# A change to a kernel

A Trainium2 kernel in raw Bass for eight cores. Each change is traced through the code before it is run; then its result is given, and at the end why.

## The inputs

The reference program's inputs, by name, type and shape, before any split over the cores:

~~~text
x: float32 [8, 512, 256]
ctx_1024: float32 [8, 1024, 256]
mask_BxSxS2_if1: int32 [8, 512, 1024]
L0_xattn_w_q: float32 [256, 256]
L0_xattn_b_q: float32 [256]
L0_xattn_w_k: float32 [256, 256]
L0_xattn_b_k: float32 [256]
L0_xattn_w_v: float32 [256, 256]
L0_xattn_b_v: float32 [256]
L0_xattn_w_o: float32 [256, 256]
L0_xattn_b_o: float32 [256]
L0_ffn_w_gate: float32 [704, 256]
L0_ffn_w_up: float32 [704, 256]
L0_ffn_w_down: float32 [256, 704]
~~~

## The kernel

This version passes the check below. Parts that the changes do not touch are left out, as marked.

~~~python
import numpy as np
def build(nc, io):
    from concourse import mybir
    from contextlib import ExitStack
    f32, bf16, i32 = mybir.dt.float32, mybir.dt.bfloat16, mybir.dt.int32
    ALU, ACT, AX = mybir.AluOpType, mybir.ActivationFunctionType, mybir.AxisListType
    P = 128
    D = io["b_v"].shape[1]
    TT = io["x"].shape[0] * io["x"].shape[2] // D
    S = TT * P
    S2 = io["mask"].shape[2] // 2
    H, DK = 16, 16
    KT = S2 // P
    DC = D // P
    HM = P // DK
    MT = H // HM
    PAR = 2
    GH = P // 32
    HALVES = 2
    QUARTERS = 4
    TH = TT // HALVES
    SH = S // HALVES
    G = HALVES * MT
    SETS = G * KT
    RING = 6
    NPROB = 3
    BLK = 16
    I = io["w_gate_up"].shape[2] // DC
    IK = io["w_down"].shape[1] // D
    IP = IK * P
    FINE = ((0, 256), (256, 256), (512, I - 512))
    WIDE = ((0, 3 * P), (3 * P, I - 3 * P))
    EPS = 1e-5
    NEG = -1e9
    ROOM = 40.0
    SCALE = DK ** -0.5
    MAGIC = 1.5 * 2.0 ** 22
    UNIT = 1.5 * 2.0 ** 22
    QSTEPS = 9
    UNTIE = 1.0 - 2.0 ** -22
    WPIECE = 704
    NWP = DC * 2 * I // WPIECE
    DPIECE = IK * D // 2
    WARM = 6
    BANKM = 7
    EARLY = {17: [("op", 0)], 18: [("op", 1)], 22: [("tq", 0)], 23: [("tq", 1)], 25: [("gu", 0, 0)], 27: [("gu", 0, 1)], 29: [("gu", 0, 2)]}
    FLAG_AT = 24
    LOOKS = {3: 0, 4: 1, 5: 2, 6: 3}
    SQUARES = {1: 0, 2: 1}
    AHEAD = {2: 2, 3: 3}
    def pieces(again, t):
        return FINE if again or t == 0 else WIDE
    TAIL = [(("gu", 1, 0), (4, 5)), (("op", 2), (AHEAD[2],)), (("op", 3), (AHEAD[3],)), (("gu", 1, 1), (0, 1)),
            (("th", 0, 0), (7,)), (("th", 0, 1), (6,)), (("th", 0, 2), (7,)), (("dn", 0), (6,)), (("tq", 2), (2,)), (("tq", 3), (3,)),
            (("gu", 2, 0), (4, 5)), (("gu", 2, 1), (0, 1)), (("gu", 3, 0), (2, 3)), (("th", 1, 0), (7,)), (("th", 1, 1), (6,)),
            (("dn", 1), (4,)), (("gu", 3, 1), (6, 7)), (("th", 2, 0), (5,)), (("th", 2, 1), (0,)), (("dn", 2), (1,)),
            (("th", 3, 0), (2,)), (("th", 3, 1), (3,)), (("dn", 3), (4,))]
    BY_ACT = [("gu", 1, 0), ("less", 2), ("op", 2), ("less", 3), ("op", 3), ("gu", 1, 1), ("th", 0, 0), ("th", 0, 1), ("th", 0, 2),
              ("absx", 2), ("absx", 3), ("dn", 0), ("tq", 2), ("tq", 3), ("abs", 1, 0, 2), ("gu", 2, 0), ("gu", 2, 1),
              ("gu", 3, 0), ("th", 1, 0), ("th", 1, 1), ("abs", 2, 0, 2), ("abs", 3, 0, 1), ("dn", 1), ("gu", 3, 1), ("th", 2, 0), ("th", 2, 1),
              ("abs", 3, 1, 2), ("dn", 2), ("th", 3, 0), ("th", 3, 1), ("dn", 3)]
    BY_POOL = [(0, 0), (0, 1), (0, 2), (1, 0), (1, 1), (2, 0), (2, 1), (3, 0)]
    BY_DVE = [(3, 1)]
    ADDED = [0, 1, 2]
    ABS = [st[1:] for st in BY_ACT if st[0] == "abs"]
    FIRST = [st for t in sorted(EARLY) for st in EARLY[t]]
    REDO = [st for t in range(TT) for st in [("op", t), ("tq", t)] + [("gu", t, ch) for ch in range(len(FINE))] + [("th", t, 0), ("th", t, 1), ("dn", t)]]
    F_STEPS = [(0,) + st for st in FIRST] + [(0,) + st for st, _ in TAIL] + [(1,) + st for st in REDO]
    FI = {st: k for k, st in enumerate(F_STEPS)}
    F_BANKS = [(BANKM,)] * len(FIRST) + [b for _, b in TAIL] + [(k % 8,) for k in range(len(REDO))]
    EARLIER = [[max((j for j in range(k) if b in F_BANKS[j]), default=None) for b in F_BANKS[k]] for k in range(len(F_STEPS))]
    GUS = [st for st in F_STEPS if st[1] == "gu"]
    WIDES = [st for st in GUS if len(F_BANKS[FI[st]]) == 2]
    DONE = len(FIRST) + len(TAIL)
    LAST = (0, "dn", 3)
    def chunks_in(st):
        if st[0]:
            return ((0, 1), (2,))[st[3]]
        return (st[3],)
    def blocks_in(st):
        if st[0]:
            return ((0, 1, 2, 3), (4, 5))[st[3]]
        if st[2] == 0:
            return (2 * st[3], 2 * st[3] + 1)
        return ((0, 1, 2), (3, 4, 5))[st[3]]
    with ExitStack() as ctx:
        def sb(name, shape, dt=f32):
            return ctx.enter_context(nc.sbuf_tensor(name, shape, dt))
        def pb(name, shape, dt=f32):
            return ctx.enter_context(nc.psum_tensor(name, shape, dt))
        def sem(name):
            return ctx.enter_context(nc.semaphore(name))
# ... lines 93 to 111 left out
        bsh = sb("bsh", [P, HALVES, MT, 2])
        v_aug = sb("v_aug", [P, KT, H, DK + 1])
        prob = sb("prob", [P, NPROB, GH, 512])
        oT, oden, oc = sb("oT", [P, 512]), sb("oden", [P, 16]), sb("oc", [P, SH])
        on = sb("on", [P, MT, S])
# ... lines 117 to 119 left out
        g_max, g_den = sb("g_max", [P, 2]), sb("g_den", [P, 2])
        g_v = mask_in[:, 0:2, :].rearrange("p t s -> p (t s)").bitcast(f32).rearrange("p (k e) -> p k e", k=KT)
        x2, xq = sb("x2", [P, TT, D]), sb("xq", [P, TT, D])
        y = xn
# ... lines 124 to 132 left out
        score = pb("score", [P, RING, 512])
        o_ps, bankM = pb("o_ps", [P, 512]), pb("bankM", [P, 512])
        def f_bank_of(k, n=0):
            u = F_BANKS[k][n]
            return score[:, u, :] if u < RING else (o_ps, bankM)[u - RING][:]
        x_loaded = [sem(f"x_loaded{u}") for u in range(HALVES)]
        ctx_loaded = [sem(f"ctx_loaded{u}") for u in range(3)]
# ... lines 140 to 147 left out
        xt_filled, xt_kept = sem("xt_filled"), sem("xt_kept")
        k_filled, k_kept, k_squared = sem("k_filled"), sem("k_kept"), sem("k_squared")
        q_filled, q_squared, q1_squared, qz_ready = (sem(n) for n in ("q_filled", "q_squared", "q1_squared", "qz_ready"))
        k1_filled, k1_kept, k1_squared, xt1_kept = sem("k1_filled"), sem("k1_kept"), sem("k1_squared"), sem("xt1_kept")
        n_filled, n_taken, diag_ready, b_filled, b_ready = (sem(n) for n in ("n_filled", "n_taken", "diag_ready", "b_filled", "b_ready"))
        v_filled, v_taken = sem("v_filled"), sem("v_taken")
        qk_done, exp_done, pv_done, o_free, o_norm = (sem(n) for n in ("qk_done", "exp_done", "pv_done", "o_free", "o_norm"))
        wgu_ready, wd_ready, w_rounded, w_scaled = (sem(n) for n in ("wgu_ready", "wd_ready", "w_rounded", "w_scaled"))
        mask_seen, flagcol_ready, fl_filled, flag_ready = (sem(n) for n in ("mask_seen", "flagcol_ready", "fl_filled", "flag_ready"))
# ... lines 157 to 166 left out
        def f_freed(eng, k):
            gu = F_STEPS[k][1] == "gu"
            eng.wait_ge(f_taken if gu else f_copied, sum((st[1] == "gu") == gu for st in F_STEPS[:k + 1]))
        def piece(k):
            if k < NWP:
                n, lo, raw, dst = WPIECE, k * WPIECE, wgu_raw, wguT[:].rearrange("p c n -> p (c n)")
                b = lo // BLK
            else:
                n, lo, raw, dst = DPIECE, (k - NWP) * DPIECE, wd_raw, wdT[:].rearrange("p k n -> p (k n)")
                b = (NWP * WPIECE + lo) // BLK
            return b, n // BLK, raw[:, lo:lo + n], dst[:, lo:lo + n]
        def blocks_of(ap):
            return ap.rearrange("p (k e) -> p k e", e=BLK)
        def each(ap):
            return ap.unsqueeze(2).to_broadcast([P, ap.shape[1], BLK])
        def v_bank(kt):
            if kt < 2:
                return score[:, 4 + kt, 0:D]
            return bankM[:, D * (kt % 2):D * (kt % 2 + 1)]
        def stand(eng):
            eng.sem_inc(passed, 1)
        def alone(eng, s, value):
            eng.wait_ge(s, value)
            stand(eng)
        def flag_of(eng):
            alone(eng, flag_ready, 1)
            return eng.value_load(flag_word[0:1, 0:1], min_val=0, max_val=1)
        @block.sync
        def _(sp):
            def load(dst, src, s):
                sp.dma_start(dst, src).then_inc(s, 16)
# ... lines 198 to 206 left out
            def load_gate_up(u):
                cols = slice(DC * I * u, DC * I * (u + 1))
                load(wgu_raw[:, cols], io["w_gate_up"][u], wgu_loaded[u])
# ... lines 210 to 217 left out
            for t in range(TT):
                if t in ADDED:
                    sp.wait_ge(y_added, t + 1)
                else:
                    f_freed(sp, FI[(0, "dn", t)])
                sp.dma_start(out[:, t, :], y[:, t, :]).then_inc(y_stored, 16)
# ... lines 224 to 226 left out
            with sp.If(flag > 0):
                alone(sp, pv_done, SETS)
                for t in range(TT):
                    alone(sp, g_kept, H * t + 1)
# ... lines 231 to 253 left out
            def inv_std(var, out, added, ready, n):
                nc.gpsimd.tensor_scalar(out, var, EPS, None, ALU.add).then_inc(added, 1)
                pool.wait_ge(added, n + 1)
                nc.gpsimd.tensor_tensor(out, out, neghalf[:].to_broadcast([P, out.shape[1]]), ALU.pow).then_inc(ready, 1)
            def scale_weight(k):
                b, nb, raw, _ = piece(k)
                pool.wait_ge(w_rounded, k + 1)
                nc.gpsimd.tensor_tensor(blocks_of(raw), blocks_of(raw), each(wsc[:, b:b + nb]), ALU.mult).then_inc(w_scaled, 1)
# ... lines 262 to 273 left out
            def factors(u):
                ts = slice(TH * u, TH * u + TH)
                pool.wait_ge(mv2_ready, TH * u + TH)
                inv_std(mv2[:, ts, 1], rstd2[:, ts], eps2_added, rstd2_ready, u)
                pool.wait_ge(rstd2_ready, u + 1)
                nc.gpsimd.tensor_tensor(rscale[:, ts, :], rfac[:].unsqueeze(1).to_broadcast([P, TH, 2]),
                                        rstd2[:, ts].unsqueeze(2).to_broadcast([P, TH, 2]), ALU.mult).then_inc(rscale_ready, 1)
            def scaled_back(n):
                t, ch = BY_POOL[n]
                lo, width = pieces(0, t)[ch]
                hi = lo + width
                v, sc = hid[:, t, lo:hi], qsc[:, t, (D + lo) // BLK:(D + hi) // BLK]
                pool.wait_ge(h_rounded, n + 1)
                nc.gpsimd.tensor_tensor(blocks_of(v), blocks_of(v), each(sc), ALU.mult).then_inc(hq_made, 1)
# ... lines 288 to 292 left out
            def add_residual(t):
                f_freed(pool, FI[(0, "dn", t)])
                nc.gpsimd.tensor_tensor(y[:, t, :], y[:, t, :], x2[:, t, :], ALU.add).then_inc(y_added, 1)
# ... lines 296 to 309 left out
        def _(act):
            act.wait_ge(ones_ready, 1)
            nc.scalar.activation(primed[:], ones[:], ACT.Exp)
            def keep_k1(n, lo, src):
                act.wait_ge(k1_filled, n)
                nc.scalar.activation(kT[:, 1, lo:lo + 256], src, ACT.Identity, bias=bk[:, 1:2]).then_inc(k1_kept, 1)
            def square_k(m, lo, n, ready):
                nc.scalar.activation(ksq[:, m, lo:lo + n], kT[:, m, lo:lo + n], ACT.Square).then_inc(ready, 1)
            def look(t):
                act.wait_ge(mask_loaded[t // 2], 16)
                nc.scalar.activation(mask_in[:, t, :].bitcast(f32), mask_in[:, t, :], ACT.Relu, scale=-1.0, bias=1.0,
                                     accum_out=zeros[:, t:t + 1]).then_inc(mask_seen, 1)
            def less_mean(t):
                act.wait_ge(neg_made, t - TH + 1)
                bank = f_bank_of(FI[(0, "op", t)])
                nc.scalar.activation(xq[:, t, :], bank[:, 0:D], ACT.Identity, bias=negmean[:, t:t + 1]).then_inc(xc_ready, 1)
            def evac(st):
# ... lines 327 to 329 left out
                if wide:
                    act.wait_ge(gate_filled, WIDES.index(st) + 1)
                else:
                    act.wait_ge(f_filled, k + 1)
                if kind == "op":
                    if st[0] == 0:
                        act.wait_ge(neg_made, t - TH + 1)
                    nc.scalar.copy(x2[:, t, :], bank[:, 0:D]).then_inc(f_copied, 1)
                elif kind == "dn":
                    nc.scalar.copy(y[:, t, :], bank[:, 0:D]).then_inc(f_copied, 1)
                elif kind == "tq":
                    nc.scalar.copy(xqT[:, t], bank[:, 0:D].rearrange("p (c s) -> p c s", c=DC)).then_inc(f_copied, 1)
                elif kind == "gu":
                    o, n = pieces(st[0], t)[st[3]]
                    if wide:
                        ins = nc.scalar.activation(hid[:, t, o:o + n], bank[:, 0:n], ACT.Silu)
                    else:
                        ins = nc.scalar.activation(hid[:, t, o:o + n], bank[:, 0:n], ACT.Tanh, scale=0.5)
                    ins.then_inc(f_tanh, 1)
                else:
                    js = blocks_in(st)
                    nc.scalar.copy(hqT[:, t, js[0]:js[-1] + 1, :].rearrange("p k t -> p (k t)"), bank[:, 0:P * len(js)]).then_inc(f_copied, 1)
            def magnitude(t, first, end):
                act.wait_ge(h_scaled, ABS.index((t, first, end)) + 1)
                lo, hi = WIDE[first][0], sum(WIDE[end - 1])
                nc.scalar.activation(fm[:, t % 2, lo:hi], hid[:, t, lo:hi], ACT.Abs, scale=2.0 ** 22).then_inc(h_abs, 1)
            def magnitude_x(t):
                act.wait_ge(x_scaled, t - TH + 1)
                nc.scalar.activation(fx[:, t - TH, :], xq[:, t, :], ACT.Abs, scale=2.0 ** 22).then_inc(x_abs, 1)
            act.wait_ge(k_kept, 1)
            square_k(0, 0, 256, k_squared)
            keep_k1(1, 0, score[:, 1, 0:256])
            act.wait_ge(k_kept, 2)
            square_k(0, 256, 256, k_squared)
            keep_k1(2, 256, score[:, 3, 0:256])
            act.wait_ge(k_kept, 3)
            square_k(0, 512, 256, k_squared)
            act.wait_ge(k_kept, 4)
            square_k(0, 768, 256, k_squared)
            act.wait_ge(xt_filled, 1)
            nc.scalar.copy(xT[:, 0].rearrange("p c s -> p (c s)"), bankM[:]).then_inc(xt_kept, 1)
            keep_k1(3, 512, score[:, 1, 0:256])
            act.wait_ge(q_filled, 1)
# ... lines 373 to 375 left out
            keep_k1(4, 768, score[:, 3, 0:256])
            for s in range(2 * SETS):
                t, p = divmod(s, 2)
                g, kt = divmod(t, KT)
                hf, m = divmod(g, MT)
                act.wait_ge(qk_done, s + 1)
                if s % (2 * KT) == 0:
                    act.wait_ge(b_ready, min(g + 1, 3))
                if t >= NPROB:
                    act.wait_ge(pv_done, t - NPROB + 1)
                u = 2 * (s % (RING // 2))
                nc.scalar.activation(prob[:, t % NPROB, 2 * p:2 * p + 2, :], score[:, u:u + 2, :], ACT.Exp, scale=SCALE,
                                     bias=bsh[:, hf, m, p:p + 1]).then_inc(exp_done, 1)
                if p == 1:
                    for st in EARLY.get(t, []):
# ... lines 391 to 394 left out
                    if t in SQUARES:
                        act.wait_ge(k1_kept, 2 + 2 * SQUARES[t])
                        square_k(1, 512 * SQUARES[t], 512, k1_squared)
            for st in BY_ACT:
                if st[0] == "abs":
                    magnitude(*st[1:])
                elif st[0] == "absx":
                    magnitude_x(st[1])
                elif st[0] == "less":
                    less_mean(st[1])
                else:
                    evac((0,) + st)
            flag = flag_of(act)
# ... lines 408 to 418 left out
        def _(dve):
            count = [0]
            rounded_to = [0] * (NWP + 2)
            def link(ins):
                count[0] += 1
                ins.then_inc(dve_chain, 1)
                dve.wait_ge(dve_chain, count[0])
# ... lines 426 to 443 left out
            def rounded(tiles, ready, lag=0):
                done = [0] * len(tiles)
                for step in range(QSTEPS + lag * (len(tiles) - 1)):
                    for i, (v, sc, rs, m, pre) in enumerate(tiles):
                        k = step - lag * i
                        if 0 <= k < QSTEPS:
# ... lines 450 to 452 left out
                            if k == QSTEPS - 1:
                                ins.then_inc(ready, 1)
                            else:
                                count[0] += 1
                                done[i] = count[0]
                                ins.then_inc(dve_chain, 1)
            def weight(ks, first, end):
                for step in range(first, end):
                    for k in ks:
                        b, nb, raw, dst = piece(k)
                        if step == 0:
                            dve.wait_ge(wgu_loaded[k // 2] if k < NWP else wd_loaded, 16)
                        elif step == QSTEPS - 1:
                            dve.wait_ge(w_scaled, k + 1)
                        else:
                            dve.wait_ge(dve_chain, rounded_to[k])
                        if step == QSTEPS - 1:
                            nc.vector.transpose(dst, raw).then_inc(wgu_ready if k < NWP else wd_ready, 1)
                            continue
                        ins = round_stage(step, raw, wsc[:, b:b + nb], wrs[:, b:b + nb], qm[:, k % 2, 0:raw.shape[1]], (1.0 / 6.0, UNTIE))
                        if step == QSTEPS - 2:
                            ins.then_inc(w_rounded, 1)
                        else:
                            count[0] += 1
                            rounded_to[k] = count[0]
                            ins.then_inc(dve_chain, 1)
            def moments(u):
                dve.wait_ge(x_loaded[u], 16)
                for t in (2 * u, 2 * u + 1):
                    ins = nc.vector.bn_stats(stat[:, t, :], xres[:, t, :])
                link(ins)
                for t in (2 * u, 2 * u + 1):
                    ins = nc.vector.bn_aggr(mv[:, t, :], stat[:, t, :])
                ins.then_inc(mv_ready, 1)
            def scaled(u):
                dve.wait_ge(mv_ready, u + 1)
                dve.wait_ge(rstd_ready, u + 1)
                for t in (2 * u, 2 * u + 1):
                    nc.vector.tensor_scalar(xn[:, t, :], xres[:, t, :], mv[:, t, 0:1], rstd[:, t:t + 1],
                                            ALU.subtract, ALU.mult).then_inc(xn_ready, 1)
            def keep_k(n, lo, src):
                dve.wait_ge(k_filled, n)
                nc.vector.tensor_scalar(kT[:, 0, lo:lo + src.shape[1]], src, bk[:, 0:1], None, ALU.add).then_inc(k_kept, 1)
            def masked(hf, m, bank):
                dve.wait_ge(q_filled, hf + 1)
                src = bank.unsqueeze(1).to_broadcast([P, PAR, SH])
                nc.vector.scalar_tensor_tensor(qz[:, m, hf], src, bq[:, m:m + 1], pm[:].unsqueeze(2).to_broadcast([P, PAR, SH]),
                                               ALU.add, ALU.mult).then_inc(qz_ready, 1)
            def square_q1(m):
                dve.wait_ge(qz_ready, 2 + m + 1)
                link(nc.vector.tensor_tensor(qsq[:, 1, m, :], qz[:, m, 1, 0, :], qz[:, m, 1, 1, :], ALU.add))
                nc.vector.tensor_tensor(qsq[:, 1, m, :], qsq[:, 1, m, :], qsq[:, 1, m, :], ALU.mult).then_inc(q1_squared, 1)
            def peak_k(n, m, half, bank):
                dve.wait_ge(n_filled, n)
                nc.vector.tensor_reduce(pk[:, m, half:half + 1], bank[0:HM, :], AX.X, ALU.max).then_inc(n_taken, 1)
            def peak_q(n, hf, bank):
                dve.wait_ge(n_filled, n)
                nc.vector.tensor_reduce(pq[:, hf, :], bank[0:HM, :].rearrange("p (m q) -> p m q", m=MT), AX.X, ALU.max).then_inc(n_taken, 1)
            def spread(hf, ms, n):
                dve.wait_ge(n_taken, n)
                for m in ms:
                    link(nc.vector.scalar_tensor_tensor(bound[:, hf, m:m + 1], pk[:, m, 0:1], pk[:, m, 1:2], pq[:, hf, m:m + 1],
                                                        ALU.max, ALU.add))
                for m in ms:
                    ins = nc.vector.tensor_scalar(diag[:, hf, m, :], ident[0:HM, 0:HM], bound[:, hf, m:m + 1], -0.5 * SCALE,
                                                  ALU.mult, ALU.mult)
                ins.then_inc(diag_ready, 1)
            def shifts(n, hf, ms, bank):
                dve.wait_ge(b_filled, n)
                src = bank[:, 0:HM * len(ms)].rearrange("p (e h) -> p e h", h=4)
                nc.vector.tensor_reduce(bsh[:, hf, ms[0]:ms[-1] + 1, :].rearrange("p m e -> p (m e)"), src, AX.X, ALU.min).then_inc(b_ready, 1)
            def keep_v(kt):
                if kt == 0:
                    dve.wait_ge(bv_loaded, 16)
                    dve.wait_ge(vones_ready, 1)
                dve.wait_ge(v_filled, kt + 1)
                bank = v_bank(kt)
                nc.vector.tensor_tensor(v_aug[:, kt, :, 0:DK], bank.rearrange("p (h e) -> p h e", e=DK),
                                        bv[:].rearrange("p (h e) -> p h e", e=DK), ALU.add).then_inc(v_taken, 1)
            def flag_inputs():
                dve.wait_ge(mask_seen, TT)
                link(nc.vector.tensor_reduce(flags[:, 0:1], zeros[:], AX.X, ALU.max))
                dve.wait_ge(b_ready, 3)
                link(nc.vector.tensor_reduce(flags[:, 1:2], bsh[:].rearrange("p f m e -> p (f m e)"), AX.X, ALU.min))
                link(nc.vector.tensor_scalar(flags[:, 2:3], flags[:, 0:1], 0.0, None, ALU.is_le))
                link(nc.vector.tensor_scalar(flags[:, 3:4], flags[:, 1:2], -ROOM, None, ALU.is_ge))
                link(nc.vector.tensor_tensor(flagcol[:], flags[:, 2:3], flags[:, 3:4], ALU.mult))
                nc.vector.tensor_scalar(flagcol[:], flagcol[:], -1.0, 1.0, ALU.mult, ALU.add).then_inc(flagcol_ready, 1)
            def flag_out():
                dve.wait_ge(fl_filled, 1)
                link(nc.vector.tensor_scalar(flag_word[:, 0:1], bankM[0:1, 0:1], 0.5, None, ALU.is_gt))
                nc.vector.tensor_copy(flag_word[:, 1:2], flag_word[:, 0:1]).then_inc(flag_ready, 1)
            def o_step(g):
                hf, m = divmod(g, MT)
                dve.wait_ge(pv_done, KT * (g + 1))
                link(nc.vector.transpose(oT[:], o_ps[:]))
                dve.sem_inc(o_free, 1)
                t1 = oT[:].rearrange("p (c r) -> p c r", r=32)
                link(nc.vector.reciprocal(oden[:].unsqueeze(2), t1[:, :, DK:DK + 1]))
                link(nc.vector.tensor_tensor(oc[:].rearrange("p (c a d) -> p a c d", a=PAR, d=DK),
                                             oT[:].rearrange("p (a c r) -> p a c r", a=PAR, r=32)[:, :, :, 0:DK],
                                             oden[:].rearrange("p (a c) -> p a c", a=PAR).unsqueeze(3).to_broadcast([P, PAR, SH // 32, DK]),
                                             ALU.mult))
                nc.vector.transpose(on[:, m, SH * hf:SH * (hf + 1)], oc[:]).then_inc(o_norm, 1)
            def project(t, again=0):
                k = FI[(again, "op", t)]
                if again:
                    f_freed(dve, k)
                else:
                    dve.wait_ge(xres_ready, t + 1)
                    dve.wait_ge(f_filled, k + 1)
# ... lines 564 to 569 left out
            def project_late(t):
                k = FI[(0, "op", t)]
                dve.wait_ge(f_filled, k + 1)
                link(nc.vector.bn_stats(stat2[:, t, :], f_bank_of(k)[:, 0:D]))
                nc.vector.bn_aggr(mv2[:, t, :], stat2[:, t, :]).then_inc(mv2_ready, 1)
                dve.wait_ge(mv2_ready, t + 1)
                nc.vector.tensor_scalar(negmean[:, t:t + 1], mv2[:, t, 0:1], -1.0, None, ALU.mult).then_inc(neg_made, 1)
            def inputs_again(t):
                nb = D // BLK
                rounded([(xq[:, t, :], qsc[:, t, 0:nb], qrs[:, t, 0:nb], xm[:, t % 2, :], (rscale[:, t, 0:1], rscale[:, t, 1:2]))], xq_ready)
# ... lines 580 to 610 left out
            def hidden(t, ch, again=0):
                st = (again, "gu", t, ch)
                k = FI[st]
                o, n = pieces(again, t)[ch]
                hg, bank = hid[:, t, o:o + n], f_bank_of(k)
                dve.wait_ge(f_tanh, GUS.index(st) + 1)
                if len(F_BANKS[k]) == 2:
                    dve.wait_ge(f_filled, k + 1)
                    nc.vector.tensor_tensor(hg, hg, f_bank_of(k, 1)[:, 0:n], ALU.mult).then_inc(f_taken, 1)
                else:
                    link(nc.vector.scalar_tensor_tensor(hg, hg, 1.0, bank[:, 0:n], ALU.add, ALU.mult))
                    nc.vector.scalar_tensor_tensor(hg, hg, 0.5, bank[:, n:2 * n], ALU.mult, ALU.mult).then_inc(f_taken, 1)
            def hidden_again(t):
                b0 = D // BLK
                tiles = []
                for ch, (lo, n) in enumerate(FINE):
                    f_freed(dve, FI[(1, "gu", t, ch)])
                    hi = lo + n
                    bs = slice(b0 + lo // BLK, b0 + hi // BLK)
                    tiles.append((hid[:, t, lo:hi], qsc[:, t, bs], qrs[:, t, bs], qm[:, t % 2, lo:hi], (1.0 / 6.0, UNTIE)))
                rounded(tiles, hq_ready)
            def of_chunks(t, first, end):
                lo = pieces(0, t)[first][0]
                hi = sum(pieces(0, t)[end - 1])
                bs = slice((D + lo) // BLK, (D + hi) // BLK)
                return hid[:, t, lo:hi], qsc[:, t, bs], qrs[:, t, bs], fm[:, t % 2, lo:hi]
            def front(t, first, end):
                v, sc, rs, m = of_chunks(t, first, end)
                f_freed(dve, FI[(0, "gu", t, end - 1)])
                for k in range(3):
                    link(round_stage(k, v, sc, rs, m, (1.0 / 6.0, UNTIE)))
                ins = round_stage(3, v, sc, rs, m, (1.0 / 6.0, UNTIE))
                if (t, first, end) in ABS:
                    ins.then_inc(h_scaled, 1)
                else:
                    link(ins)
            def back(t, first, end):
                v, sc, rs, m = of_chunks(t, first, end)
                if (t, first, end) in ABS:
                    dve.wait_ge(h_abs, ABS.index((t, first, end)) + 1)
                    link(nc.vector.scalar_tensor_tensor(v, m, UNIT, v, ALU.max, ALU.subtract))
                    for ch in range(first, end):
                        v, sc, rs, m = of_chunks(t, ch, ch + 1)
                        ins = nc.vector.scalar_tensor_tensor(v, m, UNIT, v, ALU.max, ALU.subtract)
                        if (t, ch) in BY_POOL:
                            ins.then_inc(h_rounded, 1)
                else:
                    for k in range(4, 7):
                        link(round_stage(k, v, sc, rs, xm[:, 0, 0:v.shape[1]], None))
# ... lines 660 to 663 left out
            def general():
                done = [0]
                def chain(ins):
                    done[0] += 1
                    ins.then_inc(dve_g, 1)
                    alone(dve, dve_g, done[0])
                alone(dve, f_copied, sum(st[1] != "gu" for st in F_STEPS[:DONE]))
                chain(nc.vector.tensor_copy(g_v.rearrange("p k (h e) -> p k h e", e=DK), v_aug[:, :, :, 0:DK]))
                for t in range(TT):
# ... lines 673 to 676 left out
                    for h in range(H):
# ... lines 678 to 693 left out
                        if par == 0:
                            ins = nc.vector.tensor_scalar(on[rows, m, cols], score[rows, 2, 0:P], pm[rows, 0:1], None, ALU.mult)
                        else:
                            ins = nc.vector.scalar_tensor_tensor(on[rows, m, cols], score[rows, 2, 0:P], pm[rows, 1:2], on[rows, m, cols],
                                                                 ALU.mult, ALU.add)
# ... lines 699 to 714 left out
                    for ch in range(len(FINE)):
                        hidden(t, ch, 1)
                    hidden_again(t)
            nc.vector.memset(warm[:], 0.0).then_inc(warm_ready, 1)
            nc.vector.memset(ones[:], 1.0).then_inc(ones_ready, 1)
            nc.vector.memset(ones8[:], 1.0).then_inc(ones_ready, 1)
            dve.sem_inc(g_kept, 1)
            dve.wait_ge(head_ready, 1)
            link(nc.vector.tensor_reduce(pm[:], headsum[:].rearrange("p (a b) -> p b a", b=PAR), AX.X, ALU.add))
            keep_k(1, 0, score[:, 0, 0:256])
            keep_k(2, 256, score[:, 2, 0:256])
            moments(0)
            keep_v(0)
            scaled(0)
            keep_v(1)
            keep_k(3, 512, score[:, 0, 0:256])
            keep_k(4, 768, score[:, 2, 0:256])
            peak_k(1, 0, 0, o_ps)
            peak_k(2, 0, 1, score[:, 0, :])
            masked(0, 0, score[:, 4, 0:SH])
            dve.wait_ge(q_squared, 1)
            masked(0, 1, score[:, 5, 0:SH])
            peak_q(3, 0, o_ps)
            spread(0, (0,), 3)
            shifts(1, 0, (0,), o_ps)
            moments(1)
            weight((0,), 0, 1)
            scaled(1)
            keep_v(2)
            weight((1,), 0, 1)
            weight((0, 1), 1, 3)
            keep_v(3)
            weight((0, 1), 3, 4)
            keep_v(4)
            peak_k(4, 1, 0, bankM)
            weight((0,), 4, 5)
            keep_v(5)
            peak_k(5, 1, 1, bankM)
            spread(0, (1,), 5)
            weight((1,), 4, 5)
            keep_v(6)
            shifts(2, 0, (1,), bankM)
            weight((0, 1), 5, 6)
            keep_v(7)
            weight((0, 1), 6, 8)
            dve.wait_ge(xt_filled, 2)
            nc.vector.tensor_copy(xT[:, 1].rearrange("p c s -> p (c s)"), bankM[:]).then_inc(xt1_kept, 1)
            weight((2,), 0, 1)
            o_step(0)
            weight((3,), 0, 1)
            weight((2, 3), 1, 4)
            weight((0, 1), 8, 9)
            weight((2, 3), 4, 5)
            masked(1, 0, bankM[:, 0:SH])
            masked(1, 1, bankM[:, SH:2 * SH])
            square_q1(0)
            square_q1(1)
            weight((2, 3), 5, 6)
            peak_q(6, 1, bankM)
            spread(1, (0, 1), 6)
            weight((2, 3), 6, 7)
            shifts(3, 1, (0, 1), bankM)
            weight((2, 3), 7, 8)
            weight((4, 5), 0, 2)
            o_step(1)
            weight((4, 5), 2, 3)
            project(0)
            project(1)
            weight((2, 3), 8, 9)
            inputs(0, False)
            flag_inputs()
            weight((4, 5), 3, 6)
            o_step(2)
            flag_out()
            weight((4, 5), 6, 8)
            hidden(0, 0)
            front(0, 0, 1)
            back(0, 0, 1)
            weight((4, 5), 8, 9)
            hidden(0, 1)
            front(0, 1, 2)
            back(0, 1, 2)
            hidden(0, 2)
            front(0, 2, 3)
            back(0, 2, 3)
            o_step(3)
# ... lines 801 to 807 left out
            back(1, 0, 2)
            hidden(2, 1)
            front(2, 0, 2)
            hidden(3, 0)
            front(3, 0, 1)
            back(2, 0, 2)
            back(3, 0, 1)
            hidden(3, 1)
            front(3, 1, 2)
            back(3, 1, 2)
            flag = flag_of(dve)
            with dve.If(flag > 0):
                general()
        @block.tensor
        def _(pe):
            def mm(out, lhsT, rhs, start=True, stop=True):
                return nc.tensor.matmul(out, lhsT, rhs, start=start, stop=stop)
            def project_k(bank, m, quarter):
                for c in range(DC):
                    ins = mm(bank, wk_in[:, m, c * P:(c + 1) * P], cT[:, quarter, c, :], c == 0, c == DC - 1)
                return ins
            def turn_x(bank, hf):
                for c in range(DC):
                    for t in range(TH):
                        pe.wait_ge(xn_ready, TH * hf + t + 1)
                        ins = nc.tensor.transpose(bank[:, SH * c + P * t:SH * c + P * (t + 1)], xn[:, TH * hf + t, c * P:(c + 1) * P], ident[:])
                ins.then_inc(xt_filled, 1)
            def project_q(banks, hf):
                for m in range(MT):
                    for c in range(DC):
                        ins = mm(banks[m], wq_in[:, m, c * P:(c + 1) * P], xT[:, hf, c, :], c == 0, c == DC - 1)
                ins.then_inc(q_filled, 1)
            def project_v(kt):
                for c in range(DC):
                    ins = mm(v_bank(kt), cT[:, kt // 2, c, kt % 2 * P:(kt % 2 + 1) * P], wvT[:, c, :], c == 0, c == DC - 1)
                ins.then_inc(v_filled, 1)
            def norms(bank, squares):
                mm(bank[0:HM, :], headsum[:], squares).then_inc(n_filled, 1)
            def bounds(n, hf, ms, bank):
                pe.wait_ge(diag_ready, n)
                mm(bank[:, 0:HM * len(ms)], ones8[:], diag[:, hf, ms[0]:ms[-1] + 1, :].rearrange("p m h -> p (m h)")).then_inc(b_filled, 1)
            def qk(t):
                g, kt = divmod(t, KT)
                hf, m = divmod(g, MT)
                if t == 0:
                    pe.wait_ge(n_taken, 2)
                    pe.wait_ge(k1_kept, 3)
                elif t == 1:
                    pe.wait_ge(q_squared, MT)
                    pe.wait_ge(qz_ready, 2)
                else:
                    pe.wait_ge(exp_done, 2 * t - 2)
                if kt == 0:
                    pe.wait_ge(qz_ready, g + 1)
                for j in range(GH):
                    if j == 2:
                        if t == 0:
                            pe.wait_ge(k_kept, 4)
                            pe.wait_ge(k1_kept, 4)
                        else:
                            pe.wait_ge(exp_done, 2 * t - 1)
                    rows = slice(32 * j, 32 * j + 32)
                    ins = mm(score[:, (GH * t + j) % RING, :], kT[rows, m, kt * P:(kt + 1) * P],
                             qz[rows, m, hf].rearrange("p a q -> p (a q)"))
                    if j % 2:
                        ins.then_inc(qk_done, 1)
            def pv(t):
                g, kt = divmod(t, KT)
                hf, m = divmod(g, MT)
                if g == 0:
                    pe.wait_ge(v_taken, kt + 1)
                elif kt == 0:
                    pe.wait_ge(o_free, g)
                pe.wait_ge(exp_done, 2 * t + 2)
                for par in range(PAR):
                    for j in range(GH):
                        ins = mm(o_ps[32 * j:32 * j + DK + 1, SH * par:SH * (par + 1)], v_aug[:, kt, HM * m + PAR * j + par, :],
                                 prob[:, t % NPROB, j, SH * par:SH * (par + 1)], kt == 0 and par == 0, kt == KT - 1 and par == PAR - 1)
                ins.then_inc(pv_done, 1)
            def f_step(st):
                k, again, kind, t = FI[st], st[0], st[1], st[2]
                bank = f_bank_of(k)
                for earlier, b in zip(EARLIER[k], F_BANKS[k]):
                    if not again and kind == "op" and t in AHEAD:
                        continue
                    if earlier is not None:
                        f_freed(pe, earlier)
                    elif b == BANKM:
                        pe.wait_ge(b_ready, 3)
                    elif b == RING:
                        pe.wait_ge(o_free, G)
                if k == FI[(0, "gu", 0, 0)]:
                    pe.wait_ge(flag_ready, 1)
                if kind == "op":
                    ahead, summed = not again and t in AHEAD, not again and t < TH
                    if again:
                        mm(bank[:, 0:D], ident[:], xres[:, t, :], True, False)
                    pe.wait_ge(wo_loaded, 16)
                    pe.wait_ge(o_norm, G + 1 if again else MT * (t // TH + 1))
                    for j in range(DC - 1 if ahead else 0, DC):
                        ins = mm(bank[:, 0:D], on[:, j, t * P:(t + 1) * P], woT[:, j, :], summed and j == 0, j == DC - 1)
                elif kind == "tq":
                    pe.wait_ge(xq_ready, t + 1 + again * TT)
                    for j in range(DC):
                        ins = nc.tensor.transpose(bank[:, j * P:(j + 1) * P], xq[:, t, j * P:(j + 1) * P], ident[:])
                elif kind == "gu":
                    o, n = pieces(again, t)[st[3]]
                    pe.wait_ge(wgu_ready, NWP)
                    f_freed(pe, FI[(again, "tq", t)])
                    wide = len(F_BANKS[k]) == 2
                    out = (bank[:, 0:n], f_bank_of(k, 1)[:, 0:n]) if wide else (bank[:, 0:n], bank[:, n:2 * n])
                    for half in range(2):
                        for j in range(DC):
                            ins = mm(out[half], xqT[:, t, j, :], wguT[:, j, I * half + o:I * half + o + n],
                                     j == 0 and (wide or half == 0), j == DC - 1 and (wide or half == 1))
                        if wide and half == 0:
                            ins.then_inc(gate_filled, 1)
                elif kind == "th":
                    pe.wait_ge(pad_ready, 1)
                    for ch in chunks_in(st):
                        if again:
                            pe.wait_ge(hq_ready, len(BY_DVE) + len(FINE) * t + ch + 1)
                        elif (t, ch) in BY_POOL:
                            pe.wait_ge(hq_made, BY_POOL.index((t, ch)) + 1)
                        else:
                            pe.wait_ge(hq_ready, BY_DVE.index((t, ch)) + 1)
                    for i, j in enumerate(blocks_in(st)):
                        ins = nc.tensor.transpose(bank[:, i * P:(i + 1) * P], hid[:, t, j * P:(j + 1) * P], ident[:])
                else:
                    for th in [x for x in F_STEPS if x[:3] == (again, "th", t)]:
                        if st == LAST and th[3] == 0:
                            continue
                        ins = down(st, th)
                ins.then_inc(f_filled, 1)
            def op_ahead(t):
                bank = score[:, AHEAD[t], :]
                pe.wait_ge(exp_done, 2 * SETS - 2)
                pe.wait_ge(xres_ready, t + 1)
                mm(bank[:, 0:D], ident[:], xres[:, t, :], True, False)
                pe.wait_ge(wo_loaded, 16)
                pe.wait_ge(o_norm, G - 1)
                mm(bank[:, 0:D], on[:, 0, t * P:(t + 1) * P], woT[:, 0, :], False, False)
            def down(st, th):
                k, t = FI[st], st[2]
                bank, added = f_bank_of(k), not st[0] and t in ADDED
                if th[3] == 0:
                    f_freed(pe, EARLIER[k][0])
                    if not added:
                        f_freed(pe, FI[(st[0], "op", t)])
                        mm(bank[:, 0:D], ident[:], x2[:, t, :], True, False)
                    pe.wait_ge(wd_ready, 2)
                f_freed(pe, FI[th])
                for j in blocks_in(th):
                    ins = mm(bank[:, 0:D], hqT[:, t, j, :], wdT[:, j, :], added and j == 0, j == IK - 1)
                return ins
            def keep_warm(n):
                for _ in range(n):
                    mm(score[:, 5, :], warm[:, 0:P], warm[:])
            def general():
                alone(pe, f_copied, sum(st[1] != "gu" for st in F_STEPS[:DONE]))
                alone(pe, f_taken, sum(st[1] == "gu" for st in F_STEPS[:DONE]))
                for t in range(TT):
                    for h in range(H):
                        r, m, j, par = t * H + h, h // HM, h % HM // PAR, h % PAR
                        rows = slice(32 * j, 32 * j + 32)
                        alone(pe, g_kept, r + 1)
                        for u in range(2):
                            ins = mm(score[:, u, :], qz[rows, m, t // TH, par, t % TH * P:(t % TH + 1) * P], kT[rows, m, u * 512:(u + 1) * 512])
                        ins.then_inc(g_score, 1)
                        alone(pe, g_scaled, r + 1)
                        for k in range(KT):
                            ins = nc.tensor.transpose(score[:, k // 4, (k % 4) * P:(k % 4 + 1) * P], g_prob[:, k * P:(k + 1) * P], ident[:])
                        ins.then_inc(g_turned, 1)
                        alone(pe, g_copied, r + 1)
                        for k in range(KT):
                            ins = mm(score[rows, 2, 0:P], g_v[:, k, P * m + 32 * j:P * m + 32 * j + 32],
                                     g_probT[:, k * P:(k + 1) * P], k == 0, k == KT - 1)
                        ins.then_inc(g_out, 1)
                alone(pe, g_kept, H * TT + 1)
                for st in REDO:
                    f_step((1,) + st)
            def side(t, slot):
                if slot == 0:
                    if t == 0:
                        bounds(1, 0, (0,), o_ps)
                    elif t < KT - 1:
                        pe.wait_ge(v_taken, t + 1)
                        if t in (4, 5):
                            pe.wait_ge(n_taken, t)
                        if t == 6:
                            pe.wait_ge(b_ready, 2)
                        project_v(t + 1)
                    elif t == FLAG_AT:
                        f_freed(pe, FI[(0, "tq", 1)])
                        pe.wait_ge(flagcol_ready, 1)
                        mm(bankM[0:1, 0:1], flagcol[:], ones[:]).then_inc(fl_filled, 1)
                elif t in (3, 4):
                    pe.wait_ge(v_taken, t + 2)
                    pe.wait_ge(k1_squared, t - 2)
                    norms(bankM, ksq[:, 1, 512 * (t - 3):512 * (t - 2)])
                elif t == 5:
                    pe.wait_ge(v_taken, 7)
                    bounds(2, 0, (1,), bankM)
                elif t == 7:
                    pe.wait_ge(v_taken, KT)
                    turn_x(bankM, 1)
                elif t == 10:
                    pe.wait_ge(xt1_kept, 1)
                    project_q((bankM[:, 0:SH], bankM[:, SH:2 * SH]), 1)
                elif t == 12:
                    pe.wait_ge(qz_ready, 4)
                    pe.wait_ge(q1_squared, MT)
                    norms(bankM, qsq[:, 1].rearrange("p m q -> p (m q)"))
                elif t == 13:
                    pe.wait_ge(n_taken, 6)
                    bounds(3, 1, (0, 1), bankM)
                elif t == SETS - 1:
                    op_ahead(2)
                for st in EARLY.get(t, []):
                    if slot == 1:
                        f_step((0,) + st)
            pe.wait_ge(warm_ready, 1)
            for _ in range(WARM):
                mm(o_ps[:], warm[:, 0:P], warm[:])
            pe.wait_ge(ctx_loaded[0], 16)
            pe.wait_ge(wk_loaded, 16)
            project_k(score[:, 0, 0:256], 0, 0).then_inc(k_filled, 1)
            project_k(score[:, 1, 0:256], 1, 0).then_inc(k1_filled, 1)
            pe.wait_ge(ctx_loaded[1], 16)
            project_k(score[:, 2, 0:256], 0, 1).then_inc(k_filled, 1)
            project_k(score[:, 3, 0:256], 1, 1).then_inc(k1_filled, 1)
            pe.wait_ge(wv_loaded, 16)
            project_v(0)
            project_v(1)
            pe.wait_ge(ctx_loaded[2], 16)
            pe.wait_ge(k_kept, 1)
            project_k(score[:, 0, 0:256], 0, 2).then_inc(k_filled, 1)
            pe.wait_ge(k_kept, 2)
            project_k(score[:, 2, 0:256], 0, 3).then_inc(k_filled, 1)
            pe.wait_ge(head_ready, 1)
            pe.wait_ge(k_squared, 2)
            norms(o_ps, ksq[:, 0, 0:512])
            pe.wait_ge(id_ready, 1)
            turn_x(bankM, 0)
            pe.wait_ge(k1_kept, 1)
            project_k(score[:, 1, 0:256], 1, 2).then_inc(k1_filled, 1)
            pe.wait_ge(k_kept, 3)
            pe.wait_ge(k_squared, 4)
            norms(score[:, 0, :], ksq[:, 0, 512:S2])
            pe.wait_ge(v_taken, 2)
            pe.wait_ge(wq_loaded, 16)
            pe.wait_ge(xt_kept, 1)
            project_q((score[:, 4, 0:SH], score[:, 5, 0:SH]), 0)
            pe.wait_ge(k1_kept, 2)
            project_k(score[:, 3, 0:256], 1, 3).then_inc(k1_filled, 1)
            pe.wait_ge(n_taken, 1)
            pe.wait_ge(q_squared, MT)
            norms(o_ps, qsq[:, 0].rearrange("p m q -> p (m q)"))
            pe.wait_ge(ones_ready, 2)
            for t in range(SETS + 1):
                if t < SETS:
                    qk(t)
                    side(t, 0)
                if t >= 1:
                    pv(t - 1)
                if t == SETS:
                    op_ahead(3)
                if t < SETS:
                    side(t, 1)
            for st, _ in TAIL[:-2]:
                f_step((0,) + st)
            f_freed(pe, FI[(0, "gu", 3, 0)])
            down(LAST, (0, "th", 3, 0))
            keep_warm(2)
            f_step((0, "th", 3, 1))
            f_step(LAST)
            flag = flag_of(pe)
            with pe.If(flag > 0):
                general()
def blocks(w):
    n, k = w.shape
    return np.ascontiguousarray(w.reshape(n // 32, 32, k // 128, 4, 32).transpose(3, 1, 2, 0, 4)).reshape(128, -1)
def chunked(w):
    k, n = w.shape
    return np.ascontiguousarray(w.reshape(k // 128, 128, n).transpose(1, 0, 2))
def halves(rows):
    return np.ascontiguousarray(rows.reshape(128, 2, -1).transpose(1, 0, 2))
def laid_out(i):
    gate, up, down = (np.asarray(i["L0_ffn_w_" + n]) for n in ("gate", "up", "down"))
    gate_up = np.concatenate([gate, up])
    filled = np.zeros((down.shape[0], -(-down.shape[1] // 128) * 128), down.dtype)
    filled[:, :down.shape[1]] = down
    shared = {"w_gate_up": halves(blocks(gate_up)), "w_down": blocks(filled)}
    for n in "vo":
        shared[f"w_{n}"] = chunked(np.asarray(i[f"L0_xattn_w_{n}"]).T)
        b = np.asarray(i[f"L0_xattn_b_{n}"])
        shared[f"b_{n}"] = np.ascontiguousarray(np.broadcast_to(b, (128, b.shape[0])))
    for n in "qk":
        w = np.asarray(i[f"L0_xattn_w_{n}"])
        turned = chunked(w.T).reshape(128, w.shape[1] // 128, -1, 128).transpose(0, 2, 1, 3)
        shared[f"w_{n}"] = np.ascontiguousarray(turned.reshape(128, -1))
    biases = [np.asarray(i[f"L0_xattn_b_{n}"]).reshape(-1, 128).T for n in "kq"]
    room = np.zeros((128, 64 - sum(b.shape[1] for b in biases)), biases[0].dtype)
    shared["w_k"] = np.ascontiguousarray(np.concatenate([shared["w_k"], *biases, room], axis=1))
    per_core = []
    for c in range(i["x"].shape[0]):
        ctx = chunked(np.asarray(i["ctx_1024"][c]).T)
        quarters = ctx.reshape(128, ctx.shape[1], 4, -1).transpose(2, 0, 1, 3).reshape(4, 128, -1)
        per_core.append(dict(
            shared, x=halves(chunked(np.asarray(i["x"][c]))),
# ... lines 1118 to 1120 left out
def kernel(**inputs):
    import concourse.bacc as bacc
    from concourse import mybir
    from concourse.bass_utils import run_bass_kernel_spmd as run
    per_core = laid_out(inputs)
    nc = bacc.Bacc("TRN2", target_bir_lowering=False, num_devices=1)
    io = {name: nc.dram_tensor(name, a.shape, mybir.dt.from_np(a.dtype), kind="ExternalInput").ap()
          for name, a in per_core[0].items()}
    io["out"] = nc.dram_tensor("out", np.asarray(inputs["x"]).shape[1:], mybir.dt.float32, kind="ExternalOutput").ap()
    build(nc, io)
    r = run(nc, per_core, core_ids=list(range(len(per_core))))
    return np.stack([r.results[c]["out"] for c in range(len(per_core))])
~~~

## The check

Each version is built for the chip and then run in the instruction-level simulator with its race detector on. The run must end, and the outputs must be finite and agree with the reference within bounds. A version can fail by a data race, a semaphore race, a deadlock, NaN or inf, wrong values, a read of memory that it has not written, or a refusal by the build. The simulator fills memory that was never written with NaN and refuses most reads of bytes that still belong to an earlier tile.

## Change 1, to the kernel above

~~~diff
--- before.py
+++ after.py
@@ -43,6 +43,7 @@
     DPIECE = IK * D // 2
     WARM = 6
     BANKM = 7
+    BATCH = 3
     EARLY = {17: [("op", 0)], 18: [("op", 1)], 22: [("tq", 0)], 23: [("tq", 1)], 25: [("gu", 0, 0)], 27: [("gu", 0, 1)], 29: [("gu", 0, 2)]}
     FLAG_AT = 24
     LOOKS = {3: 0, 4: 1, 5: 2, 6: 3}
@@ -846,31 +847,28 @@
             def bounds(n, hf, ms, bank):
                 pe.wait_ge(diag_ready, n)
                 mm(bank[:, 0:HM * len(ms)], ones8[:], diag[:, hf, ms[0]:ms[-1] + 1, :].rearrange("p m h -> p (m h)")).then_inc(b_filled, 1)
-            def qk(t):
+            def qk(s):
+                t, p = divmod(s, 2)
                 g, kt = divmod(t, KT)
                 hf, m = divmod(g, MT)
-                if t == 0:
+                if s == 0:
                     pe.wait_ge(n_taken, 2)
                     pe.wait_ge(k1_kept, 3)
-                elif t == 1:
+                elif s == 1:
+                    pe.wait_ge(k_kept, 4)
+                    pe.wait_ge(k1_kept, 4)
+                elif s == 2:
                     pe.wait_ge(q_squared, MT)
                     pe.wait_ge(qz_ready, 2)
                 else:
-                    pe.wait_ge(exp_done, 2 * t - 2)
-                if kt == 0:
+                    pe.wait_ge(exp_done, s - 2)
+                if kt == 0 and p == 0:
                     pe.wait_ge(qz_ready, g + 1)
-                for j in range(GH):
-                    if j == 2:
-                        if t == 0:
-                            pe.wait_ge(k_kept, 4)
-                            pe.wait_ge(k1_kept, 4)
-                        else:
-                            pe.wait_ge(exp_done, 2 * t - 1)
+                for j in (2 * p, 2 * p + 1):
                     rows = slice(32 * j, 32 * j + 32)
                     ins = mm(score[:, (GH * t + j) % RING, :], kT[rows, m, kt * P:(kt + 1) * P],
                              qz[rows, m, hf].rearrange("p a q -> p (a q)"))
-                    if j % 2:
-                        ins.then_inc(qk_done, 1)
+                ins.then_inc(qk_done, 1)
             def pv(t):
                 g, kt = divmod(t, KT)
                 hf, m = divmod(g, MT)
@@ -1064,16 +1062,33 @@
             pe.wait_ge(q_squared, MT)
             norms(o_ps, qsq[:, 0].rearrange("p m q -> p (m q)"))
             pe.wait_ge(ones_ready, 2)
-            for t in range(SETS + 1):
-                if t < SETS:
-                    qk(t)
-                    side(t, 0)
-                if t >= 1:
-                    pv(t - 1)
-                if t == SETS:
-                    op_ahead(3)
-                if t < SETS:
-                    side(t, 1)
+            qk(0)
+            qk(1)
+            side(0, 0)
+            qk(2)
+            side(0, 1)
+            for s in range(3, 2 * SETS, BATCH):
+                last = min(s + BATCH, 2 * SETS)
+                for r in range(s, last):
+                    qk(r)
+                a = (last - 1) // 2
+                if last == 2 * SETS:
+                    side(a, 0)
+                    pv(a - 1)
+                    side(a, 1)
+                elif last % 2 == 0:
+                    side(a - 1, 0)
+                    pv(a - 2)
+                    side(a - 1, 1)
+                    side(a, 0)
+                else:
+                    side(a - 1, 0)
+                    pv(a - 3)
+                    side(a - 2, 1)
+                    pv(a - 2)
+                    side(a - 1, 1)
+            pv(SETS - 1)
+            op_ahead(3)
             for st, _ in TAIL[:-2]:
                 f_step((0,) + st)
             f_freed(pe, FI[(0, "gu", 3, 0)])
~~~

### Trace

1. Diff, in order.
   - `BATCH = 3` is added as a constant.
   - `qk(t)` becomes `qk(s)`, with `t, p = divmod(s, 2)`. Each call makes two matmuls into two `score` banks, with one `qk_done` increment. The waits on `n_taken`, `k1_kept`, `k_kept`, `q_squared`, `qz_ready` and `exp_done` are redistributed.
   - The loop over `t` on PE becomes a hand-written head, a loop over `s` in steps of 3, and a tail. It reorders `side` and `pv`, which touch `bankM`, `o_ps`, `score` and, among others, the semaphores `b_filled`, `b_ready`, `n_filled`, `v_filled`, `fl_filled`, `f_filled`, `pv_done`.

2. Constants. `H, DK = 16, 16` gives `HM` = 8, `MT` = 2 and `G` = 4. K is built from four 256-column quarters, so `S2` = 1024, `KT` = 8, `SETS` = 32 and `2 * SETS` = 64.

3. Banks of `qk(s)`. `(GH * t + j) % RING` with `j in (2 * p, 2 * p + 1)` gives banks 2s and 2s+1 modulo 6: s=0 takes 0,1; s=1 takes 2,3; s=2 takes 4,5; s=3 takes 0,1 again. ACT reads `u = 2 * (s % (RING // 2))`, the same pair. Is reuse protected? `pe.wait_ge(exp_done, s - 2)` means that exp s-3, the last reader of that pair, has finished. s=3 waits for 1, s=63 for 61. The ring is safe.

4. First trips of `qk`. Old `t == 0` waited for `k_kept` 4 and `k1_kept` 4 before j=2; now `s == 1` does so, before the same matmuls. Old `t == 1` waited for `q_squared` and `qz_ready` 2 before banks 4 and 5; now `s == 2` does. The old `exp_done` wait at 2t-1 equals s-2 for s=2t+1, so s=3 waits for 1. `kt == 0 and p == 0` keeps the `qz_ready` wait at s=0, 16, 32, 48, and the p=1 matmuls follow it on the same queue. No wait is lost.

5. Does `qk` running ahead block on `prob`? ACT's exp for t >= 3 waits for `pv_done` t-2. Batch s=9 needs exps 6, 7, 8, with t up to 4, hence pv(1). Batch s=6 has already issued pv(1) and pv(2). Batch s=15 needs exp 14 (t=7), hence pv(4), which batch s=12 would issue. The pv order alone makes no cycle.

6. Order of sides, by hand.
   - Head: qk 0, qk 1, side(0,0), qk 2, side(0,1).
   - s=3: `last` = 6, `a` = 2, even: side(1,0), pv(0), side(1,1), side(2,0).
   - s=6: `last` = 9, `a` = 4, odd: side(3,0), pv(1), side(2,1), pv(2), side(3,1).
   - s=9: `last` = 12, `a` = 5, even: side(4,0), pv(3), side(4,1), side(5,0).
   - s=12: `last` = 15, `a` = 7, odd: side(6,0), pv(4), side(5,1), pv(5), side(6,1).
   - s=60: `last` = 63, `a` = 31: side(30,0), pv(28), side(29,1), pv(29), side(30,1).
   - s=63: `last` = 64: side(31,0), pv(30), side(31,1); then pv(31) and `op_ahead(3)`.

   Every side and pv occurs once. In the odd branch, however, side(a-1,0) now precedes side(a-2,1), whereas the old loop ran side(t,1) before side(t+1,0).

7. Do the sides before s=12 get what they wait for? side(1,0) waits for `v_taken` 2, supplied by the `project_v(0)` and `project_v(1)` before the loop. side(3,1) waits for `v_taken` 5 and `k1_squared` 1: `project_v(4)` was issued in side(3,0), and ACT squares after exp 3, whose scores exist. side(4,0) waits for `n_taken` 4, whose norms came in side(3,1) of batch s=6. side(5,0) waits for `n_taken` 5, whose norms come in side(4,1), just ahead of it. PE gets this far, and the swap at s=6 is harmless because side(2,1) is empty.

8. Is the swap at s=12 harmless? side(6,0) runs:
   `if t == 6: pe.wait_ge(b_ready, 2)`, then `project_v(7)`.
   The printed increments of `b_ready` are in `shifts`. The first is `shifts(1, 0, (0,), o_ps)`. The second is `shifts(2, 0, (1,), bankM)`, which begins with `dve.wait_ge(b_filled, n)`, n = 2. `b_filled` is raised only by `bounds`: once in side(0,0), and the second time in
   `elif t == 5: ... bounds(2, 0, (1,), bankM)`, that is side(5,1).
   side(5,1) stands behind side(6,0) and pv(4) in PE's own program order.

9. Could anything else supply the second increment? The counts are closed: ACT waits for `min(g + 1, 3)`, and `flag_inputs` and the `BANKM` case in `f_step` wait for 3, matching exactly three `shifts` calls. Could PE pass the wait? The wait sits on PE's sequence; the Trainium skill's TensorE page allows only LDWEIGHTS to be pulled ahead, while matmuls stay in program order. The matmul of `bounds(2)` therefore cannot run before the wait in front of it is met.

10. The resulting cycle: PE waits for `b_ready` 2; DVE, in `shifts(2, ...)` after `keep_v(6)`, waits for `b_filled` 2; that needs PE's later `bounds(2)`. ACT finishes the exps already fed and then waits for `qk_done`. Nothing breaks the cycle, on any timing.

11. Remaining swap sites. At s=48, `last` = 51 and `a` = 25 give side(24,0), pv(22), side(23,1). side(24,0) at `FLAG_AT` does `f_freed(pe, FI[(0, "tq", 1)])`, yet `("tq", 1)` is in `EARLY[23]` and is issued only in side(23,1). That is a second cycle of the same kind, never reached.

12. Is some race met before s=12? Early `bankM` writes are separated from DVE reads by `v_taken` and `n_taken`. The first `pv` into `o_ps` follows `exp_done`, which follows `b_ready` 1 and so the read in `shifts(1)`. The left-out parts of `evac` and the weight helpers do not bear on these waits. No earlier fault appears.

13. Weighing: the bank ring, the `exp_done` waits and the pv order hold. The odd branch places the `b_ready` wait of side(6,0) ahead of the `bounds` that leads to it, which is a certain deadlock on every schedule; the one at t=24 lies later. The forecast is a hang at s=12.

Verdict before the run: it deadlocks (chance of passing: 2 in 100).

### Result

The version deadlocked.

~~~text
DeadlockException: Deadlock detected!
simulate(): machine quiescent with 27 timeline(s) still parked — deadlock:
  core 0 I-144: parked on SemWait { wait: SyncWait { sync_type: semaphore, id: 157, ant_name: Some("w_rounded"), wait_mode: sem_ge_imm, wait_value: Some(1), wait_reg: None }, receive_overhead_ns: 35 }
  core 0 I-274: parked on SemWait { wait: SyncWait { sync_type: semaphore, id: 152, ant_name: Some("pv_done"), wait_mode: sem_ge_imm, wait_value: Some(5), wait_reg: None }, receive_overhead_ns: 8 }
  core 0 I-3735: parked on SemWait { wait: SyncWait { sync_type: semaphore, id: 147, ant_name: Some("b_ready"), wait_mode: sem_ge_imm, wait_value: Some(2), wait_reg: None }, receive_overhead_ns: 29 }
  core 0 I-69: parked on SemWait { wait: SyncWait { sync_type: semaphore, id: 196, ant_name: Some("y_added"), wait_mode: sem_ge_imm, wait_value: Some(1), wait_reg: None }, receive_overhead_ns: 0 }
  core 0 I-880: parked on SemWait { wait: SyncWait { sync_type: semaphore, id: 146, ant_name: Some("b_filled"), wait_mode: sem_ge_imm, wait_value: Some(2), wait_reg: None }, receive_overhead_ns: 7 }
[cut]
~~~

## Trying a fix

Steps 8 and 10 found it: `b_ready` 2 is side(6,0)'s wait on PE, `b_filled` 2 is DVE's in `shifts(2, ...)`; `pv_done` 5 fits exp t=7, behind pv(4). Putting side(a-1,0) after side(a-2,1) cures this and step 11's site. The message is cut.

~~~diff
--- before.py
+++ after.py
@@ -1083,7 +1083,7 @@
                     side(a, 0)
                 else:
-                    side(a - 1, 0)
                     pv(a - 3)
                     side(a - 2, 1)
+                    side(a - 1, 0)
                     pv(a - 2)
                     side(a - 1, 1)
~~~

Every `side` and `pv` now keeps its old relative order; only `qk` runs earlier. The risk is a `qk` that needs an exp behind an ACT `evac` whose `side` is still pending. side(t,1) must precede qk(2t+5). The odd batch stops at qk(2a) with t = a-2 pending, and the even one at qk(2a+1) with t = a-1, so both hold. The `prob` waits need only pvs already issued. Left-out lines leave a small doubt. Chance of passing: 92 in 100.

The patched version passed the check.

The run confirms that the swapped order ends and passes; the patched version was not run on a chip. The patch cures the fault, adds no wait and gives up nothing of the change: the batches of three `qk` calls stay. The same swap mends s = 48, though no run tested that site alone. The forecast's bound, `side(t,1)` before `qk(2t+5)`, recounts correctly where `EARLY` holds an entry for t, if the left-out body of ACT's loop over `EARLY` is the `evac`.

## Why change 1 failed

On an in-order queue, a wait must not stand ahead of work on the same queue that its increment needs. The rule comes from PE's program order. Before the change, the loop over `t` protected these lines, since `side(t, 1)` ran before `side(t + 1, 0)`.

A chip would hang too: PE does not run a matmul that stands behind an unmet wait, and the Trainium skill's page "Debugging Trainium Hangs" names an unsatisfiable set of semaphore waits as a usual cause.

The trace in hindsight. The forecast was right. Steps 6 and 8 decided it. Step 10 is false in "ACT finishes the exps already fed and then waits for `qk_done`": `qk(14)` is already issued, so `qk_done` 15 is available, and exp 14 has t = 7, which waits for `pv_done` 7 − 3 + 1 = 5, as the message shows. The cycle itself is unaffected. Step 11's second cycle recounts correctly at s = 48, though the failing version never reached it; the patched version lacks it, because `side(23, 1)` now comes before `side(24, 0)`. The first run bears out that PE got past the earlier sides.

To carry over. When a change to a loop regroups per-step side work on an in-order queue, list every pair of calls whose order flips and check that no wait in the moved-up call depends on an increment fed by the moved-down one.
